# A change to a kernel

A Trainium2 kernel in raw Bass. Each change is traced through the code before it is run; then its result is given, and at the end why.

## The inputs

The reference program's inputs, by name, type and shape:

~~~text
r_dense: float32 [2048, 13]
r_sparse_idx: int32 [2048, 26]
L0_rec_emb_tables: float32 [26, 12500, 64]
L0_rec_dw1: float32 [13, 64]
L0_rec_db1: float32 [64]
L0_rec_dw2: float32 [64, 64]
L0_rec_db2: float32 [64]
L0_rec_ow1: float32 [2079, 512]
L0_rec_ob1: float32 [512]
L0_rec_ow2: float32 [512, 256]
L0_rec_ob2: float32 [256]
L0_rec_ow3: float32 [256, 128]
L0_rec_ob3: float32 [128]
L0_rec_ow4: float32 [128, 1]
L0_rec_ob4: float32 [1]
~~~

## The kernel

This version passes the check below.

~~~python
from contextlib import ExitStack
import numpy as np
import concourse.bass as bass
from concourse import mybir
F32 = mybir.dt.float32
I32 = mybir.dt.int32
U32 = mybir.dt.uint32
U8 = mybir.dt.uint8
ALU = mybir.AluOpType
ACT = mybir.ActivationFunctionType
P = 128
GROUPS = [(0, 4), (4, 8), (8, 12), (12, 13)]
SP_TILES = [2, 4, 5, 7, 8, 10, 12, 13, 15]
ROW_TILES = SP_TILES
SP_ROWS = 32
BATCHES = [(0, 4), (4, 8), (8, 12), (12, 14), (14, 15), (15, 16)]
LAST = BATCHES[-1][0]
LAST_GROUPS = [(0, 4), (4, 8), (8, 10), (10, 12), (12, 13)]
def kernel_body(
    nc: bass.Bass,
    dense_t: bass.AP,
    idx: bass.AP,
    first: bass.AP,
    row_idx: bass.AP,
    table: bass.AP,
    dw1: bass.AP,
    dw2: bass.AP,
    ow1: bass.AP,
    ow1_pairs: bass.AP,
    ow2: bass.AP,
    ow3: bass.AP,
    ow4: bass.AP,
    biases: bass.AP,
    ident: bass.AP,
    out: bass.AP,
    V: int,
):
    ND, B = dense_t.shape
    D = dw1.shape[1]
    H1, H2, H3 = ow1.shape[1], ow2.shape[1], ow3.shape[1]
    TILES = B // P
    ROW_BYTES = 4 * D
    NF = idx.shape[2]
    NP = NF // 2
    SLOTS = NF + 1
    NDELTA = (SLOTS - 1) // 2
    NPAIR = SLOTS * NDELTA
    QUAD = 32
    PC = 3
    PR = ow1_pairs.shape[0] // PC
    M1, M2 = H1 // P, H2 // P
    CHUNK = 512
    RING = 4
    NG = len(GROUPS)
    N = max(b - a for a, b in BATCHES) * P
    SETS = P // QUAD
    HALF = QUAD // 2
    GCOLS = SETS * SLOTS
    assert PR * PC >= NPAIR + 1 and PR <= P and 2 * D == P and H3 == P and H1 == CHUNK and GROUPS[-1][1] == NP
    assert TILES == BATCHES[-1][1] == 16
    with ExitStack() as ctx:
        def sb(name, shape, dt=F32):
            return ctx.enter_context(nc.sbuf_tensor(name, shape, dt))
        def psum(name, shape):
            return ctx.enter_context(nc.psum_tensor(name, shape, F32))
        def sem(name):
            return ctx.enter_context(nc.semaphore(name))
        tr_ps = psum("tr_ps", [P, 2, CHUNK])
        gram_ps = psum("gram_ps", [P, SETS, CHUNK])
        l1_ps = [psum(f"l1_ps{i}", [P, CHUNK]) for i in range(2)]
        first_sb = sb("first_sb", [P, 2, NF], I32)
        idx_raw = sb("idx_raw", [P, TILES, NF], I32)
        wrap = sb("wrap", [P, TILES, NF])
        idx_f = sb("idx_f", [P, TILES, NF])
        rows = sb("rows", [P, TILES, NF], U32)
        row_raw = sb("row_raw", [len(ROW_TILES), P], I32)
        row_wrap = sb("row_wrap", [len(ROW_TILES), P])
        row_f = sb("row_f", [len(ROW_TILES), P])
        row_n = sb("row_n", [len(ROW_TILES), P])
        row_of = sb("row_of", [len(ROW_TILES), P], I32)
        row_pair = sb("row_pair", [P, len(ROW_TILES), 2 * D])
        emb = sb("emb", [P, RING, NP, 2 * D])
        feat = [sb(f"feat{i}", [P, NP, P]) for i in range(2)]
        slots = [sb(f"slots{i}", [P, HALF, SETS, QUAD]) for i in range(2)]
        gram_c = sb("gram_c", [P, QUAD, SLOTS])
        gram_b = [sb(f"gram_b{i}", [P, SLOTS + NDELTA, QUAD]) for i in range(2)]
        pairs_b = [sb(f"pairs_b{i}", [P, PC * PR]) for i in range(2)]
        pairs = [sb(f"pairs{i}", [PR, PC, P]) for i in range(2)]
        dense_sb = sb("dense_sb", [ND, B])
        dense_h = sb("dense_h", [D, B])
        dense_e = sb("dense_e", [D, B])
        dw1_sb = sb("dw1_sb", [ND, D])
        dw2_sb = sb("dw2_sb", [D, D])
        w1_sb = sb("w1_sb", [P, NP, H1])
        w1d_sb = sb("w1d_sb", [D, H1])
        w1p_sb = sb("w1p_sb", [PR, PC, H1])
        w2_sb = sb("w2_sb", [P, M1, H2])
        w3_sb = sb("w3_sb", [P, M2, H3])
        w4_sb = sb("w4_sb", [P, 1])
        bias_sb = sb("bias_sb", [P, 6])
        ident_sb = sb("ident_sb", [P, P])
        h1 = [sb(f"h1_{i}", [P, H1]) for i in range(2)]
        h1t = [sb(f"h1t{i}", [P, M1, N]) for i in range(2)]
        h2 = sb("h2", [P, M2, N])
        h3 = sb("h3", [P, N])
        y = sb("y", [1, B])
        OB2, OB3, DB1, DB2, OB4 = 0, M2, M2 + 1, M2 + 2, M2 + 3
        first_in = sem("first_in")
        idx_in = sem("idx_in")
        dense_w_in = sem("dense_w_in")
        ident_in = sem("ident_in")
        w1_in = [sem(f"w1_in{n}") for n in range(NG)]
        w1x_in = sem("w1x_in")
        w234_in = sem("w234_in")
        gathered = [[sem(f"gathered{r}_{n}") for n in range(NG)] for r in range(RING)]
        row_gathered = [sem(f"row_gathered{i}") for i in range(len(ROW_TILES))]
        row_idx_in = sem("row_idx_in")
        row_step = sem("row_step")
        last_gathered = [sem(f"last_gathered{i}") for i in range(2)]
        out_stored = sem("out_stored")
        idx_step = sem("idx_step")
        rows_in = sem("rows_in")
        consts_in = sem("consts_in")
        dense1_done = sem("dense1_done")
        dense2_done = sem("dense2_done")
        dense_h_ready = sem("dense_h_ready")
        dense_e_ready = sem("dense_e_ready")
        transposed = sem("transposed")
        feat_act = sem("feat_act")
        feat_dve = sem("feat_dve")
        dense_slot = sem("dense_slot")
        slots_act = sem("slots_act")
        slots_dve = sem("slots_dve")
        gram_done = sem("gram_done")
        gram_act = sem("gram_act")
        gram_dve = sem("gram_dve")
        gram_turned = sem("gram_turned")
        gram_ext = sem("gram_ext")
        pairs_picked = sem("pairs_picked")
        pairs_turned = sem("pairs_turned")
        pairs_in = sem("pairs_in")
        l1_done = sem("l1_done")
        h1_ready = sem("h1_ready")
        h1_turned = sem("h1_turned")
        h1t_ready = sem("h1t_ready")
        l2_done = sem("l2_done")
        l3_done = sem("l3_done")
        l4_done = sem("l4_done")
        upper_out = sem("upper_out")
        last_picked = sem("last_picked")
        last_ext = sem("last_ext")
        last_l1 = sem("last_l1")
        last_h1 = sem("last_h1")
        last_l2 = sem("last_l2")
        last_h2 = sem("last_h2")
        last_l3 = sem("last_l3")
        last_h3 = sem("last_h3")
        last_l4 = sem("last_l4")
        last_y = sem("last_y")
        table_bytes = table.bitcast(U8).rearrange("(o v) d -> o (v d)", o=1)
        w1_dram = ow1[D:D + NP * P, :].rearrange("(k p) n -> p k n", p=P)
        def row_numbers(engine, first, count):
            i, p = divmod(first, P)
            return nc.values_load_multi_w_load_instructions(
                row_of[i:i + 1, p:p + count], engines=[engine], min_val=0, max_val=(NF * V - 1) * ROW_BYTES,
                skip_runtime_bounds_check_because="DVE clamps every row number")[1]
        block = ctx.enter_context(nc.Block())
        def end_stage(t):
            if 4 <= t < 12:
                return divmod(t - 4, 4)
            return {12: (2, 0), 13: (2, 2), 14: (3, 2)}.get(t)
        def mid_stages(t):
            return {13: [(2, 1)], 14: [(2, 3), (3, 0), (3, 1)]}.get(t, [])
        def groups(t):
            return LAST_GROUPS if t == LAST else GROUPS
        def out_count(stage):
            return 4 * stage[0] + stage[1] + 1
        def upper_ps(b, s):
            if b == 3 and s < 2:
                return gram_ps[:, 2 + s, :]
            if b == 4:
                return l1_ps[0][:] if s == 1 else gram_ps[:, 3, :]
            return tr_ps[:, 1, :]
        def last_ps(s):
            return l1_ps[0][:] if s == 1 else tr_ps[:, 0 if s == 2 else 1, :]
        def upper_cols(b):
            return (BATCHES[b][1] - BATCHES[b][0]) * P
        @block.sync
        def _(sp):
            sp.dma_start(first_sb[:], first).then_inc(first_in, 16)
            sp.dma_start(ident_sb[:], ident).then_inc(ident_in, 16)
            for n, (a, b) in enumerate(GROUPS):
                sp.dma_start(w1_sb[:, a:b, :], w1_dram[:, a:b, :]).then_inc(w1_in[n], 16)
            sp.dma_start(w1d_sb[:], ow1[0:D, :]).then_inc(w1x_in, 16)
            sp.dma_start(w1p_sb[:], ow1_pairs.rearrange("(c r) n -> r c n", r=PR)).then_inc(w1x_in, 16)
            sp.wait_ge(row_step, 4)
            for i in range(len(SP_TILES)):
                for p in range(0, P, SP_ROWS):
                    r = row_numbers(mybir.EngineType.SP, i * P + p, SP_ROWS)
                    for k in range(SP_ROWS):
                        sp.dma_start(row_pair[p + k:p + k + 1, i, D:2 * D].bitcast(U8),
                                     table_bytes[:, bass.ds(r[k], ROW_BYTES)]).then_inc(row_gathered[i], 16)
            for b, (a, e) in enumerate(BATCHES):
                if a == LAST:
                    sp.wait_ge(last_y, 1)
                else:
                    sp.wait_ge(upper_out, 4 * b + 4)
                sp.dma_start(out[a * P:e * P, :].rearrange("b o -> o b"), y[:, a * P:e * P]).then_inc(out_stored, 16)
            sp.wait_ge(out_stored, 16 * len(BATCHES))
        @block.gpsimd
        def _(pool):
            for t in range(TILES):
                pool.wait_ge(rows_in, min(t, 1) + 1)
                if t >= 1:
                    pool.wait_ge(transposed, (t - 1) * NG + 1)
                for n, (a, b) in enumerate(GROUPS):
                    by_row = n == NG - 1 and t in ROW_TILES
                    for c in range(2 * a, 2 * b - by_row):
                        home = row_pair[:, ROW_TILES.index(t)] if by_row else emb[:, t % RING, c // 2]
                        pool.indirect_dma_start(
                            out=home[:, c % 2 * D:(c % 2 + 1) * D], out_offset=None, in_=table,
                            in_offset=bass.IndirectOffsetOnAxis(ap=rows[:, t, c:c + 1], axis=0),
                        ).then_inc(last_gathered[(c // 2 - a) // 2] if t == LAST and n == 2 else gathered[t % RING][n], 16)
        @block.vector
        def _(dve):
            step = 0
            for a, b in ((0, 1), (1, TILES)):
                if a == 0:
                    dve.wait_ge(first_in, 16)
                    r = first_sb[:, 1:2, :]
                else:
                    dve.wait_ge(idx_in, 16)
                    r = idx_raw[:, a:b, :]
                w, f = wrap[:, a:b, :], idx_f[:, a:b, :]
                base = first_sb[:, 0:1, :].to_broadcast([P, b - a, NF])
                nc.vector.tensor_scalar(w, r, 0.0, float(V), ALU.is_lt, ALU.mult).then_inc(idx_step, 1)
                dve.wait_ge(idx_step, step + 1)
                nc.vector.scalar_tensor_tensor(out=f, in0=r, scalar=float(-V), in1=w,
                                               op0=ALU.max, op1=ALU.add).then_inc(idx_step, 1)
                dve.wait_ge(idx_step, step + 2)
                nc.vector.scalar_tensor_tensor(out=rows[:, a:b, :], in0=f, scalar=float(V - 1), in1=base,
                                               op0=ALU.min, op1=ALU.add).then_inc(rows_in, 1)
                step += 2
            dve.wait_ge(row_idx_in, 16)
            nc.vector.tensor_scalar(row_wrap[:], row_raw[:], 0.0, float(V), ALU.is_lt, ALU.mult).then_inc(row_step, 1)
            dve.wait_ge(row_step, 1)
            nc.vector.scalar_tensor_tensor(out=row_f[:], in0=row_raw[:], scalar=float(-V), in1=row_wrap[:],
                                           op0=ALU.max, op1=ALU.add).then_inc(row_step, 1)
            dve.wait_ge(row_step, 2)
            nc.vector.tensor_scalar(row_n[:], row_f[:], float(V - 1), float((NF - 1) * V),
                                    ALU.min, ALU.add).then_inc(row_step, 1)
            dve.wait_ge(row_step, 3)
            nc.vector.tensor_single_scalar(row_of[:], row_n[:], float(ROW_BYTES), ALU.mult).then_inc(row_step, 1)
            for i in range(2):
                nc.vector.memset(slots[i][:, :, :, SLOTS:QUAD], 0.0).then_inc(consts_in, 1)
                nc.vector.memset(pairs_b[i][:, NPAIR:NPAIR + 1], 1.0).then_inc(consts_in, 1)
                nc.vector.memset(pairs_b[i][:, NPAIR + 1:PC * PR], 0.0).then_inc(consts_in, 1)
            dve.wait_ge(dense_w_in, 4 * 16)
            def evac_features(t, n):
                a, b = groups(t)[n]
                src = tr_ps[:, n % 2, 0:(b - a) * P].rearrange("p (k c) -> p k c", c=P)
                dve.wait_ge(transposed, t * NG + n + 1)
                nc.vector.tensor_copy(feat[t % 2][:, a:b, :], src).then_inc(feat_dve, 1)
            def group_slots(t, n):
                a, b = groups(t)[n]
                dve.wait_ge(transposed, t * NG + n + 1)
                for half, base in ((0, a), (1, NP + a)):
                    src = tr_ps[half * D:(half + 1) * D, n % 2, 0:(b - a) * P].rearrange(
                        "p (k c h j) -> p h j c k", k=b - a, h=2, j=HALF)
                    for h in range(2):
                        last = nc.vector.tensor_copy(slots[t % 2][h * D:(h + 1) * D, :, :, base:base + b - a], src[:, h])
                last.then_inc(slots_dve, 1)
            def pairs_copy(t):
                dve.wait_ge(pairs_turned, t + 1)
                nc.vector.tensor_copy(pairs[t % 2][:], tr_ps[0:PR, 0, 0:PC * P].rearrange(
                    "p (c b) -> p c b", b=P)).then_inc(pairs_in, 1)
            def hidden1_turn(t):
                dve.wait_ge(h1_turned, t + 1)
                b = sum(t >= e for _, e in BATCHES)
                c = (t - BATCHES[b][0]) * P
                nc.vector.tensor_copy(h1t[b % 2][:, :, c:c + P],
                                      l1_ps[t % 2][:].rearrange("p (m b) -> p m b", b=P)).then_inc(h1t_ready, 1)
            def gram_copies(t, half):
                dve.wait_ge(gram_done, 2 * t + half + 1)
                if half == 0 and t >= 1:
                    dve.wait_ge(gram_turned, t)
                for q in (2, 3):
                    rows_q = slice(q * QUAD, (q + 1) * QUAD)
                    src = gram_ps[rows_q, :, 0:SETS * GCOLS].rearrange(
                        "p (h k) (r c g) -> p h k r c g", h=2, r=SETS, c=SETS)[:, :, :, :, q, :]
                    dst = gram_c[rows_q].rearrange("p (h w k r) g -> p h w k r g", h=2, w=2, k=2)[:, :, half]
                    last = nc.vector.tensor_copy(dst, src)
                last.then_inc(gram_dve, 1)
            def turn_gram(t):
                dve.wait_ge(gram_act, 2 * t + 2)
                dve.wait_ge(gram_dve, 2 * t + 2)
                if t >= 2:
                    dve.wait_ge(pairs_picked, t - 1)
                nc.vector.transpose(gram_b[t % 2][:, 0:SLOTS, :],
                                    gram_c[:].rearrange("p i g -> p g i")).then_inc(gram_turned, 1)
            def hidden2(b):
                n = upper_cols(b)
                dve.wait_ge(l2_done, 2 * b + 2)
                nc.vector.tensor_scalar(h2[:, 1, 0:n], upper_ps(b, 1)[:, 0:n], bias_sb[:, OB2 + 1:OB2 + 2], 0.0,
                                        ALU.add, ALU.max).then_inc(upper_out, 1)
            def turn_last_gram():
                dve.wait_ge(gram_done, 2 * LAST + 1)
                src = gram_ps[:, 0:2, :].rearrange("p k (j g) -> p g (k j)", g=QUAD)[:, 0:SLOTS, :]
                nc.vector.transpose(gram_b[LAST % 2][:, 0:SLOTS, :], src).then_inc(gram_turned, 1)
            def pick_high_pairs():
                g = gram_b[LAST % 2]
                dve.wait_ge(gram_turned, LAST + 1)
                nc.vector.tensor_copy(g[:, SLOTS:SLOTS + NDELTA, SLOTS - NDELTA:SLOTS],
                                      g[:, 0:NDELTA, SLOTS - NDELTA:SLOTS]).then_inc(last_ext, 1)
                dve.wait_ge(last_ext, 1)
                flat = g[:].rearrange("p g f -> p (g f)")
                n = NDELTA + 1
                src = bass.AP(tensor=flat.tensor, offset=flat.offset + QUAD + n * (QUAD + 1),
                              ap=[flat.ap[0], [QUAD + 1, SLOTS - n], [QUAD, NDELTA]])
                nc.vector.tensor_copy(pairs_b[LAST % 2][:, n * NDELTA:NPAIR].rearrange("p (s d) -> p s d", d=NDELTA),
                                      src).then_inc(last_picked, 1)
            def last_hidden2():
                dve.wait_ge(last_l2, 2)
                nc.vector.tensor_scalar(h2[:, 1, 0:P], last_ps(1)[:, 0:P], bias_sb[:, OB2 + 1:OB2 + 2], 0.0,
                                        ALU.add, ALU.max).then_inc(last_h2, 1)
            for t in range(LAST):
                if t >= 1:
                    gram_copies(t - 1, 0)
                    if end_stage(t - 1) and end_stage(t - 1)[1] == 1:
                        hidden2(end_stage(t - 1)[0])
                    gram_copies(t - 1, 1)
                    turn_gram(t - 1)
                    pairs_copy(t - 1)
                evac_features(t, 1)
                group_slots(t, 1)
                if t >= 1:
                    hidden1_turn(t - 1)
                for b, s in mid_stages(t):
                    if s == 1:
                        hidden2(b)
                evac_features(t, 3)
                group_slots(t, 3)
            gram_copies(14, 0)
            gram_copies(14, 1)
            turn_gram(14)
            pairs_copy(14)
            evac_features(15, 1)
            group_slots(15, 1)
            hidden1_turn(14)
            hidden2(4)
            evac_features(15, 3)
            group_slots(15, 3)
            group_slots(15, 4)
            evac_features(15, 4)
            turn_last_gram()
            pick_high_pairs()
            pairs_copy(15)
            last_hidden2()
        @block.scalar
        def _(act):
            act.dma_start(idx_raw[:], idx).then_inc(idx_in, 16)
            act.dma_start(bias_sb[:], biases).then_inc(dense_w_in, 16)
            act.dma_start(dense_sb[:], dense_t).then_inc(dense_w_in, 16)
            act.dma_start(dw1_sb[:], dw1).then_inc(dense_w_in, 16)
            act.dma_start(dw2_sb[:], dw2).then_inc(dense_w_in, 16)
            act.dma_start(row_raw[:], row_idx).then_inc(row_idx_in, 16)
            act.wait_ge(dense_w_in, 4 * 16)
            for c in range(B // CHUNK):
                cols = slice(c * CHUNK, (c + 1) * CHUNK)
                act.wait_ge(dense1_done, c + 1)
                nc.scalar.activation(dense_h[:, cols], gram_ps[0:D, c, :], ACT.Relu,
                                     bias=bias_sb[0:D, DB1:DB1 + 1]).then_inc(dense_h_ready, 1)
            for c in range(B // CHUNK):
                cols = slice(c * CHUNK, (c + 1) * CHUNK)
                act.wait_ge(dense2_done, c + 1)
                nc.scalar.activation(dense_e[:, cols], gram_ps[0:D, c, :], ACT.Relu,
                                     bias=bias_sb[0:D, DB2:DB2 + 1]).then_inc(dense_e_ready, 1)
            act.wait_ge(dense_e_ready, B // CHUNK)
            def evac_features(t, n):
                a, b = groups(t)[n]
                src = tr_ps[:, n % 2, 0:(b - a) * P].rearrange("p (k c) -> p k c", c=P)
                act.wait_ge(transposed, t * NG + n + 1)
                nc.scalar.copy(feat[t % 2][:, a:b, :], src).then_inc(feat_act, 1)
            def group_slots(t, n):
                a, b = groups(t)[n]
                for half, base in ((0, a), (1, NP + a)):
                    src = tr_ps[half * D:(half + 1) * D, n % 2, 0:(b - a) * P].rearrange(
                        "p (k c h j) -> p h j c k", k=b - a, h=2, j=HALF)
                    for h in range(2):
                        last = nc.scalar.copy(slots[t % 2][h * D:(h + 1) * D, :, :, base:base + b - a], src[:, h])
                last.then_inc(slots_act, 1)
            def gram_copies(t, half):
                act.wait_ge(gram_done, 2 * t + half + 1)
                if half == 0 and t >= 1:
                    act.wait_ge(gram_turned, t)
                for q in (0, 1):
                    rows_q = slice(q * QUAD, (q + 1) * QUAD)
                    src = gram_ps[rows_q, :, 0:SETS * GCOLS].rearrange(
                        "p (h k) (r c g) -> p h k r c g", h=2, r=SETS, c=SETS)[:, :, :, :, q, :]
                    dst = gram_c[rows_q].rearrange("p (h w k r) g -> p h w k r g", h=2, w=2, k=2)[:, :, half]
                    last = nc.scalar.copy(dst, src)
                last.then_inc(gram_act, 1)
            def pick_pairs(t):
                act.wait_ge(gram_turned, t + 1)
                g = gram_b[t % 2]
                nc.scalar.copy(g[:, SLOTS:SLOTS + NDELTA, SLOTS - NDELTA:SLOTS],
                               g[:, 0:NDELTA, SLOTS - NDELTA:SLOTS]).then_inc(gram_ext, 1)
                act.wait_ge(gram_ext, t + 1)
                flat = g[:].rearrange("p g f -> p (g f)")
                src = bass.AP(tensor=flat.tensor, offset=flat.offset + QUAD,
                              ap=[flat.ap[0], [QUAD + 1, SLOTS], [QUAD, NDELTA]])
                nc.scalar.copy(pairs_b[t % 2][:, 0:NPAIR].rearrange("p (s d) -> p s d", d=NDELTA), src).then_inc(
                    pairs_picked, 1)
            def hidden1(t):
                act.wait_ge(l1_done, t + 1)
                nc.scalar.activation(h1[t % 2][:], l1_ps[t % 2][:], ACT.Relu).then_inc(h1_ready, 1)
            def hidden2(b):
                n = upper_cols(b)
                act.wait_ge(l2_done, 2 * b + 1)
                nc.scalar.activation(h2[:, 0, 0:n], upper_ps(b, 0)[:, 0:n], ACT.Relu,
                                     bias=bias_sb[:, OB2:OB2 + 1]).then_inc(upper_out, 1)
            def hidden3(b):
                n = upper_cols(b)
                act.wait_ge(l3_done, b + 1)
                nc.scalar.activation(h3[:, 0:n], upper_ps(b, 2)[:, 0:n], ACT.Relu,
                                     bias=bias_sb[:, OB3:OB3 + 1]).then_inc(upper_out, 1)
            def result(b):
                n, c = upper_cols(b), BATCHES[b][0] * P
                act.wait_ge(l4_done, b + 1)
                nc.scalar.activation(y[0:1, c:c + n], upper_ps(b, 3)[0:1, 0:n], ACT.Identity,
                                     bias=bias_sb[0:1, OB4:OB4 + 1]).then_inc(upper_out, 1)
            def dense_slots(t):
                src = dense_e[:, t * P:(t + 1) * P].rearrange("p (c h j) -> p h j c", h=2, j=HALF)
                for h in range(2):
                    last = nc.scalar.copy(slots[t % 2][h * D:(h + 1) * D, :, :, NF], src[:, h])
                last.then_inc(dense_slot, 1)
            def upper_act(b, s):
                if s == 0:
                    hidden2(b)
                elif s == 2:
                    hidden3(b)
                elif s == 3:
                    result(b)
            def pick_low_pairs():
                act.wait_ge(gram_turned, LAST + 1)
                flat = gram_b[LAST % 2][:].rearrange("p g f -> p (g f)")
                n = NDELTA + 1
                src = bass.AP(tensor=flat.tensor, offset=flat.offset + QUAD,
                              ap=[flat.ap[0], [QUAD + 1, n], [QUAD, NDELTA]])
                nc.scalar.copy(pairs_b[LAST % 2][:, 0:n * NDELTA].rearrange("p (s d) -> p s d", d=NDELTA),
                               src).then_inc(last_picked, 1)
            def last_hidden1(part):
                m = slice(2 * part, 2 * part + 2)
                act.wait_ge(last_l1, part + 1)
                src = (l1_ps[LAST % 2][:, 0:2 * P], gram_ps[:, 2, 0:2 * P])[part].rearrange("p (m b) -> p m b", b=P)
                nc.scalar.activation(h1t[1][:, m, 0:P], src, ACT.Relu).then_inc(last_h1, 1)
            def last_hidden2():
                act.wait_ge(last_l2, 1)
                nc.scalar.activation(h2[:, 0, 0:P], last_ps(0)[:, 0:P], ACT.Relu,
                                     bias=bias_sb[:, OB2:OB2 + 1]).then_inc(last_h2, 1)
            def last_hidden3():
                act.wait_ge(last_l3, 1)
                nc.scalar.activation(h3[:, 0:P], last_ps(2)[:, 0:P], ACT.Relu,
                                     bias=bias_sb[:, OB3:OB3 + 1]).then_inc(last_h3, 1)
            def last_result():
                act.wait_ge(last_l4, 1)
                nc.scalar.activation(y[0:1, LAST * P:B], last_ps(3)[0:1, 0:P], ACT.Identity,
                                     bias=bias_sb[0:1, OB4:OB4 + 1]).then_inc(last_y, 1)
            for t in range(LAST):
                if t >= 1:
                    gram_copies(t - 1, 0)
                    if end_stage(t - 1):
                        upper_act(*end_stage(t - 1))
                    gram_copies(t - 1, 1)
                evac_features(t, 0)
                group_slots(t, 0)
                if t >= 1:
                    pick_pairs(t - 1)
                    hidden1(t - 1)
                dense_slots(t)
                if t == 0:
                    act.dma_start(w2_sb[:], ow2.rearrange("(k p) n -> p k n", p=P)).then_inc(w234_in, 16)
                    act.dma_start(w3_sb[:], ow3.rearrange("(k p) n -> p k n", p=P)).then_inc(w234_in, 16)
                    act.dma_start(w4_sb[:], ow4).then_inc(w234_in, 16)
                for stage in mid_stages(t):
                    upper_act(*stage)
                evac_features(t, 2)
                group_slots(t, 2)
            gram_copies(14, 0)
            hidden3(3)
            gram_copies(14, 1)
            result(3)
            evac_features(15, 0)
            group_slots(15, 0)
            pick_pairs(14)
            hidden1(14)
            dense_slots(15)
            hidden2(4)
            evac_features(15, 2)
            group_slots(15, 2)
            hidden3(4)
            result(4)
            pick_low_pairs()
            last_hidden1(0)
            last_hidden1(1)
            last_hidden2()
            last_hidden3()
            last_result()
        @block.tensor
        def _(pe):
            pe.addr_align(256, offset=34)
            pe.wait_ge(dense_w_in, 4 * 16)
            for c in range(B // CHUNK):
                nc.tensor.matmul(gram_ps[0:D, c, :], dw1_sb[:], dense_sb[:, c * CHUNK:(c + 1) * CHUNK],
                                 start=True, stop=True).then_inc(dense1_done, 1)
            for c in range(B // CHUNK):
                pe.wait_ge(dense_h_ready, c + 1)
                nc.tensor.matmul(gram_ps[0:D, c, :], dw2_sb[:], dense_h[:, c * CHUNK:(c + 1) * CHUNK],
                                 start=True, stop=True).then_inc(dense2_done, 1)
            pe.wait_ge(ident_in, 16)
            pe.wait_ge(consts_in, 6)
            pe.wait_ge(dense_e_ready, B // CHUNK)
            def transposes(t, n):
                a, b = GROUPS[n]
                if 2 * t + n // 2 > 0:
                    pe.wait_ge((slots_act, slots_dve)[n % 2], 2 * t + n // 2)
                if n == 1 and t >= 1 and end_stage(t - 1):
                    pe.wait_ge(upper_out, out_count(end_stage(t - 1)))
                if n == 2 and t >= 1:
                    pe.wait_ge(pairs_in, t)
                if n == 3 and mid_stages(t):
                    pe.wait_ge(upper_out, out_count(mid_stages(t)[0]))
                fewer = [u for u in ROW_TILES if u % RING == t % RING and u <= t and n == NG - 1]
                pe.wait_ge(gathered[t % RING][n], (t // RING + 1) * 32 * (b - a) - 16 * len(fewer))
                if t in fewer:
                    pe.wait_ge(row_gathered[ROW_TILES.index(t)], 16 * P)
                for k in range(a, b):
                    home = row_pair[:, ROW_TILES.index(t), :] if t in fewer else emb[:, t % RING, k, :]
                    last = nc.tensor.transpose(tr_ps[:, n % 2, (k - a) * P:(k - a + 1) * P], home, ident_sb[:])
                last.then_inc(transposed, 1)
            def last_transposes(n):
                a, b = LAST_GROUPS[n]
                if n in (2, 3):
                    pe.wait_ge(last_gathered[n - 2], 32 * (b - a))
                else:
                    pe.wait_ge(gathered[LAST % RING][3], (LAST // RING + 1) * 32 - 16 * len(
                        [u for u in ROW_TILES if u % RING == LAST % RING]))
                    pe.wait_ge(row_gathered[ROW_TILES.index(LAST)], 16 * P)
                for k in range(a, b):
                    home = row_pair[:, ROW_TILES.index(LAST), :] if n == 4 else emb[:, LAST % RING, k, :]
                    last = nc.tensor.transpose(tr_ps[:, n % 2, (k - a) * P:(k - a + 1) * P], home, ident_sb[:])
                last.then_inc(transposed, 1)
            def turn_pairs(t, evacuated):
                pe.wait_ge(slots_act, evacuated)
                if t == LAST:
                    pe.wait_ge(feat_dve, 2 * LAST + 3)
                    pe.wait_ge(last_picked, 2)
                else:
                    pe.wait_ge(pairs_picked, t + 1)
                for c in range(PC):
                    mm = nc.tensor.transpose(tr_ps[0:PR, 0, c * P:(c + 1) * P],
                                             pairs_b[t % 2][:, c * PR:(c + 1) * PR], ident_sb[:])
                mm.then_inc(pairs_turned, 1)
            def gram(t, half):
                if half == 0:
                    pe.wait_ge(dense_slot, t + 1)
                    pe.wait_ge(slots_act, 2 * t + 2)
                    pe.wait_ge(slots_dve, 2 * t + 2)
                    if t == 14:
                        pe.wait_ge(upper_out, out_count((3, 1)))
                if 2 * t + half > 0:
                    pe.wait_ge(gram_act, 2 * t + half)
                    pe.wait_ge(gram_dve, 2 * t + half)
                for j in range(half * HALF // 2, (half + 1) * HALF // 2):
                    for h in range(2):
                        x = slots[t % 2][h * D:(h + 1) * D, j]
                        bank, r = 2 * h + j // SETS % 2, j % SETS
                        mm = nc.tensor.matmul(gram_ps[:, bank, r * GCOLS:(r + 1) * GCOLS],
                                              x.rearrange("p c f -> p (c f)"), x[:, :, 0:SLOTS],
                                              start=True, stop=True)
                mm.then_inc(gram_done, 1)
            def features1(t, a, b):
                for n in range(a, b):
                    if n == 0:
                        if t == 0:
                            pe.wait_ge(w1x_in, 32)
                            for w in w1_in:
                                pe.wait_ge(w, 16)
                        if t >= 2:
                            pe.wait_ge(h1t_ready, t - 1)
                        nc.tensor.matmul(l1_ps[t % 2][:], dense_e[:, t * P:(t + 1) * P], w1d_sb[:],
                                         start=True, stop=False)
                    else:
                        if n in (1, 9):
                            pe.wait_ge(feat_act, 2 * t + 1 + n // 9)
                        if n in (5, 13):
                            pe.wait_ge(feat_dve, 2 * t + 1 + n // 13)
                        nc.tensor.matmul(l1_ps[t % 2][:], feat[t % 2][:, n - 1, :], w1_sb[:, n - 1, :],
                                         start=False, stop=False)
            def pairs1(t):
                pe.wait_ge(pairs_in, t + 1)
                for c in range(PC):
                    mm = nc.tensor.matmul(l1_ps[t % 2][:], pairs[t % 2][:, c, :], w1p_sb[:, c, :],
                                          start=False, stop=c == PC - 1)
                mm.then_inc(l1_done, 1)
            def turn_hidden1(t):
                pe.wait_ge(h1_ready, t + 1)
                for m in range(M1):
                    mm = nc.tensor.transpose(l1_ps[t % 2][:, m * P:(m + 1) * P], h1[t % 2][:, m * P:(m + 1) * P],
                                             ident_sb[:])
                mm.then_inc(h1_turned, 1)
            def upper(b, s, evacuated):
                n = upper_cols(b)
                pe.wait_ge(slots_dve, evacuated)
                if b + s > 0 and (b, s) not in ((3, 1), (4, 1)):
                    pe.wait_ge(upper_out, 4 * b + s)
                if (b, s) == (3, 0):
                    pe.wait_ge(gram_act, 2 * 13 + 2)
                    pe.wait_ge(gram_dve, 2 * 13 + 2)
                if s == 0:
                    pe.wait_ge(h1t_ready, BATCHES[b][1])
                    if b == 0:
                        pe.wait_ge(w234_in, 48)
                if s in (0, 1):
                    for k in range(M1):
                        mm = nc.tensor.matmul(upper_ps(b, s)[:, 0:n], w2_sb[:, k, s * P:(s + 1) * P], h1t[b % 2][:, k, 0:n],
                                              start=(k == 0), stop=(k == M1 - 1))
                    mm.then_inc(l2_done, 1)
                elif s == 2:
                    for k in range(M2):
                        mm = nc.tensor.matmul(upper_ps(b, s)[:, 0:n], w3_sb[:, k, :], h2[:, k, 0:n],
                                              start=(k == 0), stop=(k == M2 - 1))
                    mm.then_inc(l3_done, 1)
                else:
                    nc.tensor.matmul(upper_ps(b, s)[0:1, 0:n], w4_sb[:], h3[:, 0:n], start=True, stop=True).then_inc(l4_done, 1)
            def last_gram():
                pe.wait_ge(slots_dve, 2 * LAST + 3)
                for j in range(HALF):
                    for c in range(SETS):
                        for h in range(2):
                            x = slots[LAST % 2][h * D:(h + 1) * D, j, c]
                            mm = nc.tensor.matmul(gram_ps[c * QUAD:(c + 1) * QUAD, h, j * QUAD:j * QUAD + SLOTS],
                                                  x, x[:, 0:SLOTS], start=True, stop=True)
                mm.then_inc(gram_done, 1)
            def last_l1_ps(m):
                return (l1_ps[LAST % 2][:], gram_ps[:, 2, :])[m // 2][:, m % 2 * P:(m % 2 + 1) * P]
            def last_features1(a, b):
                for n in range(a, b):
                    if n == 0:
                        pe.wait_ge(h1t_ready, LAST - 1)
                        pe.wait_ge(gram_act, 2 * LAST)
                        pe.wait_ge(gram_dve, 2 * LAST)
                        w, x = w1d_sb[:], dense_e[:, LAST * P:B]
                    else:
                        if n in (1, 9):
                            pe.wait_ge(feat_act, 2 * LAST + 1 + n // 9)
                        if n in (5, 11, 13):
                            pe.wait_ge(feat_dve, 2 * LAST + 1 + n // 11 + n // 13)
                        w, x = w1_sb[:, n - 1, :], feat[LAST % 2][:, n - 1, :]
                    for m in range(M1):
                        nc.tensor.matmul(last_l1_ps(m), w[:, m * P:(m + 1) * P], x,
                                         start=(n == 0 and m % 2 == 0), stop=False)
            def last_pairs1():
                pe.wait_ge(pairs_in, LAST + 1)
                for m in range(M1):
                    for c in range(PC):
                        mm = nc.tensor.matmul(last_l1_ps(m), w1p_sb[:, c, m * P:(m + 1) * P],
                                              pairs[LAST % 2][:, c, :], start=False, stop=c == PC - 1 and m % 2 == 1)
                    if m % 2 == 1:
                        mm.then_inc(last_l1, 1)
            def last_layer2():
                for part in range(2):
                    pe.wait_ge(last_h1, part + 1)
                    for s in range(M2):
                        for k in (2 * part, 2 * part + 1):
                            mm = nc.tensor.matmul(last_ps(s)[:, 0:P], w2_sb[:, k, s * P:(s + 1) * P],
                                                  h1t[1][:, k, 0:P], start=(k == 0), stop=(k == M1 - 1))
                        if part == 1:
                            mm.then_inc(last_l2, 1)
            def last_layer3():
                pe.wait_ge(last_h2, 2)
                for k in range(M2):
                    mm = nc.tensor.matmul(last_ps(2)[:, 0:P], w3_sb[:, k, :], h2[:, k, 0:P],
                                          start=(k == 0), stop=(k == M2 - 1))
                mm.then_inc(last_l3, 1)
            def last_layer4():
                pe.wait_ge(last_h3, 1)
                nc.tensor.matmul(last_ps(3)[0:1, 0:P], w4_sb[:], h3[:, 0:P], start=True, stop=True).then_inc(last_l4, 1)
            for t in range(LAST):
                if t >= 1:
                    gram(t - 1, 1)
                transposes(t, 0)
                features1(t, 0, 5)
                if t >= 1:
                    turn_pairs(t - 1, 2 * t + 1)
                    pairs1(t - 1)
                transposes(t, 1)
                if t >= 1:
                    turn_hidden1(t - 1)
                features1(t, 5, 9)
                for stage in mid_stages(t):
                    upper(*stage, 2 * t + 1)
                transposes(t, 2)
                transposes(t, 3)
                features1(t, 9, 14)
                gram(t, 0)
                if end_stage(t):
                    upper(*end_stage(t), 2 * t + 2)
            gram(14, 1)
            upper(3, 3, 30)
            transposes(15, 0)
            last_features1(0, 5)
            turn_pairs(14, 31)
            pairs1(14)
            pe.wait_ge(upper_out, 16)
            transposes(15, 1)
            turn_hidden1(14)
            last_features1(5, 9)
            upper(4, 0, 31)
            upper(4, 1, 31)
            pe.wait_ge(pairs_in, 15)
            last_transposes(2)
            last_features1(9, 11)
            pe.wait_ge(dense_slot, LAST + 1)
            pe.wait_ge(slots_act, 2 * LAST + 2)
            last_transposes(3)
            upper(4, 2, 31)
            last_transposes(4)
            upper(4, 3, 31)
            last_features1(11, 12)
            last_gram()
            last_features1(12, 14)
            turn_pairs(15, 32)
            last_pairs1()
            last_layer2()
            last_layer3()
            last_layer4()
def pair_rows(slots, deltas, emb_of_slot):
    n = len(emb_of_slot)
    number = {}
    for f in range(n):
        for g in range(f + 1, n):
            number[f, g] = len(number)
    order = []
    for s in range(slots):
        for d in range(1, deltas + 1):
            f, g = emb_of_slot[s], emb_of_slot[(s + d) % slots]
            order.append(number[min(f, g), max(f, g)])
    return order
def kernel(**inputs):
    import numpy as _np
    import concourse.bacc as _bacc
    from concourse import mybir as _mybir
    from concourse.bass_utils import run_bass_kernel_spmd as _run
    x = {k.removeprefix("L0_rec_"): _np.asarray(v) for k, v in inputs.items()}
    NF, V, D = x["emb_tables"].shape
    B = x["r_dense"].shape[0]
    NP, SLOTS = NF // 2, NF + 1
    tiles = B // P
    idx = x["r_sparse_idx"].reshape(tiles, P, NF).transpose(1, 0, 2)
    emb_of_slot = [2 * k + 1 for k in range(NP)] + [2 * k + 2 for k in range(NP)] + [0]
    ow1_pairs = _np.zeros((3 * 118, x["ow1"].shape[1]), _np.float32)
    ow1_pairs[0:351] = x["ow1"][SLOTS * D:][_np.array(pair_rows(SLOTS, NF // 2, emb_of_slot))]
    ow1_pairs[351] = x["ob1"]
    biases = _np.zeros((P, 6), _np.float32)
    biases[:, 0:2] = x["ob2"].reshape(2, P).T
    biases[:, 2] = x["ob3"]
    biases[0:D, 3] = x["db1"]
    biases[0:D, 4] = x["db2"]
    biases[0, 5] = x["ob4"][0]
    base = _np.tile(_np.arange(NF, dtype=_np.int32) * V, (P, 1))
    arrays = {
        "dense_t_dram": x["r_dense"].T,
        "idx_dram": idx,
        "first_dram": _np.stack([base, idx[:, 0]], axis=1),
        "row_idx_dram": _np.stack([idx[:, t, NF - 1] for t in ROW_TILES]),
        "table_dram": x["emb_tables"].reshape(NF * V, D),
        "dw1_dram": x["dw1"],
        "dw2_dram": x["dw2"],
        "ow1_dram": x["ow1"],
        "ow1_pairs_dram": ow1_pairs,
        "ow2_dram": x["ow2"],
        "ow3_dram": x["ow3"],
        "ow4_dram": x["ow4"],
        "biases_dram": biases,
        "ident_dram": _np.eye(P, dtype=_np.float32),
    }
    arrays = {k: _np.ascontiguousarray(v) for k, v in arrays.items()}
    nc = _bacc.Bacc("TRN2", target_bir_lowering=False, num_devices=1)
    args = [nc.dram_tensor(k, a.shape, _mybir.dt.from_np(a.dtype), kind="ExternalInput").ap()
            for k, a in arrays.items()]
    args.append(nc.dram_tensor("out_dram", (B, 1), F32, kind="ExternalOutput").ap())
    kernel_body(nc, *args, V)
    r = _run(nc, [arrays], core_ids=[0])
    return r.results[0]["out_dram"]
~~~

## The check

Each version is built for the chip and then run in the instruction-level simulator with its race detector on. The run must end, and the outputs must be finite and agree with the reference within bounds. A version can fail by a data race, a semaphore race, a deadlock, NaN or inf, wrong values, a read of memory that it has not written, or a refusal by the build. The simulator fills memory that was never written with NaN and refuses most reads of bytes that still belong to an earlier tile. The race detector takes semaphore waits and drains, with what follows from them, as order. Queue order serves between TensorE's matmuls and transposes, except in the row-tile case below; on another engine it does not order a compute instruction's write after an earlier compute instruction's read, whatever the distance. It also counts as data races, when nothing orders them, two engines on one PSUM bank and 32-partition quadrant, reads included; two matmuls from different row tiles of one tiling mode into one bank and quadrant; and two Pool instructions in which different Q7 cores both read or both write the same 16 partitions, the cores being counted from each operand's start partition. A wait on an engine's compute instruction covers its earlier compute instructions. Most reads of SBUF or PSUM bytes last written under another tensor's name are refused, padding included.

## Change 1, to the kernel above

~~~diff
--- before.py
+++ after.py
@@ -147,7 +147,11 @@
         l3_done = sem("l3_done")
         l4_done = sem("l4_done")
         upper_out = sem("upper_out")
-        last_picked = sem("last_picked")
+        last_two = sem("last_two")
+        last_moved = sem("last_moved")
+        last_low = sem("last_low")
+        last_high = sem("last_high")
+        last_pairs_in = [sem(f"last_pairs_in{c}") for c in range(PC)]
         last_ext = sem("last_ext")
         last_l1 = sem("last_l1")
         last_h1 = sem("last_h1")
@@ -183,6 +187,17 @@
             return tr_ps[:, 1, :]
         def last_ps(s):
             return l1_ps[0][:] if s == 1 else tr_ps[:, 0 if s == 2 else 1, :]
+        def two_ps(h, part):
+            return ((tr_ps[:, 1, :], gram_ps[:, 3, :]), (l1_ps[0][:], tr_ps[:, 0, :]))[h][part]
+        def two_move(h, part, q):
+            rows_q = slice(q * QUAD, (q + 1) * QUAD)
+            n = HALF // 2
+            src = two_ps(h, part)[rows_q, 0:n * 2 * SLOTS].rearrange("p (j c g) -> p j c g", c=2, g=SLOTS)[:, :, q - 2, :]
+            dst = gram_ps[rows_q, h, part * n * QUAD:(part + 1) * n * QUAD].rearrange(
+                "p (j g) -> p j g", g=QUAD)[:, :, 0:SLOTS]
+            return dst, src
+        def last_turned(c):
+            return (tr_ps[0:PR, 0, 0:P], tr_ps[0:PR, 1, 0:P], l1_ps[0][0:PR, 0:P])[c]
         def upper_cols(b):
             return (BATCHES[b][1] - BATCHES[b][0]) * P
         @block.sync
@@ -303,8 +318,22 @@
                 dve.wait_ge(l2_done, 2 * b + 2)
                 nc.vector.tensor_scalar(h2[:, 1, 0:n], upper_ps(b, 1)[:, 0:n], bias_sb[:, OB2 + 1:OB2 + 2], 0.0,
                                         ALU.add, ALU.max).then_inc(upper_out, 1)
+            def last_group_slots(n):
+                a, b = groups(LAST)[n]
+                dve.wait_ge(transposed, LAST * NG + n + 1)
+                src = tr_ps[0:D, n % 2, 0:(b - a) * P].rearrange("p (k c h j) -> p h j c k", k=b - a, h=2, j=HALF)
+                for h in range(2):
+                    last = nc.vector.tensor_copy(slots[LAST % 2][h * D:(h + 1) * D, :, :, a:b], src[:, h])
+                last.then_inc(slots_dve, 1)
+            def move_twos():
+                for part in range(2):
+                    dve.wait_ge(last_two, 2 * part + 2)
+                    for h in range(2):
+                        last = nc.vector.tensor_copy(*two_move(h, part, 3))
+                last.then_inc(last_moved, 1)
             def turn_last_gram():
                 dve.wait_ge(gram_done, 2 * LAST + 1)
+                dve.wait_ge(last_moved, 2)
                 src = gram_ps[:, 0:2, :].rearrange("p k (j g) -> p g (k j)", g=QUAD)[:, 0:SLOTS, :]
                 nc.vector.transpose(gram_b[LAST % 2][:, 0:SLOTS, :], src).then_inc(gram_turned, 1)
             def pick_high_pairs():
@@ -318,7 +347,10 @@
                 src = bass.AP(tensor=flat.tensor, offset=flat.offset + QUAD + n * (QUAD + 1),
                               ap=[flat.ap[0], [QUAD + 1, SLOTS - n], [QUAD, NDELTA]])
                 nc.vector.tensor_copy(pairs_b[LAST % 2][:, n * NDELTA:NPAIR].rearrange("p (s d) -> p s d", d=NDELTA),
-                                      src).then_inc(last_picked, 1)
+                                      src).then_inc(last_high, 1)
+            def last_pairs_copy(c):
+                dve.wait_ge(pairs_turned, LAST + 1 + c)
+                nc.vector.tensor_copy(pairs[LAST % 2][:, c, :], last_turned(c)).then_inc(last_pairs_in[c], 1)
             def last_hidden2():
                 dve.wait_ge(last_l2, 2)
                 nc.vector.tensor_scalar(h2[:, 1, 0:P], last_ps(1)[:, 0:P], bias_sb[:, OB2 + 1:OB2 + 2], 0.0,
@@ -350,11 +382,14 @@
             hidden2(4)
             evac_features(15, 3)
             group_slots(15, 3)
-            group_slots(15, 4)
+            last_group_slots(4)
+            dve.wait_ge(slots_act, 2 * LAST + 3)
             evac_features(15, 4)
+            move_twos()
             turn_last_gram()
             pick_high_pairs()
-            pairs_copy(15)
+            last_pairs_copy(0)
+            last_pairs_copy(2)
             last_hidden2()
         @block.scalar
         def _(act):
@@ -441,6 +476,19 @@
                     hidden3(b)
                 elif s == 3:
                     result(b)
+            def last_group_slots(n):
+                a, b = groups(LAST)[n]
+                act.wait_ge(transposed, LAST * NG + n + 1)
+                src = tr_ps[D:2 * D, n % 2, 0:(b - a) * P].rearrange("p (k c h j) -> p h j c k", k=b - a, h=2, j=HALF)
+                for h in range(2):
+                    last = nc.scalar.copy(slots[LAST % 2][h * D:(h + 1) * D, :, :, NP + a:NP + b], src[:, h])
+                last.then_inc(slots_act, 1)
+            def move_twos():
+                for part in range(2):
+                    act.wait_ge(last_two, 2 * part + 2)
+                    for h in range(2):
+                        last = nc.scalar.copy(*two_move(h, part, 2))
+                last.then_inc(last_moved, 1)
             def pick_low_pairs():
                 act.wait_ge(gram_turned, LAST + 1)
                 flat = gram_b[LAST % 2][:].rearrange("p g f -> p (g f)")
@@ -448,7 +496,10 @@
                 src = bass.AP(tensor=flat.tensor, offset=flat.offset + QUAD,
                               ap=[flat.ap[0], [QUAD + 1, n], [QUAD, NDELTA]])
                 nc.scalar.copy(pairs_b[LAST % 2][:, 0:n * NDELTA].rearrange("p (s d) -> p s d", d=NDELTA),
-                               src).then_inc(last_picked, 1)
+                               src).then_inc(last_low, 1)
+            def last_pairs_copy(c):
+                act.wait_ge(pairs_turned, LAST + 1 + c)
+                nc.scalar.copy(pairs[LAST % 2][:, c, :], last_turned(c)).then_inc(last_pairs_in[c], 1)
             def last_hidden1(part):
                 m = slice(2 * part, 2 * part + 2)
                 act.wait_ge(last_l1, part + 1)
@@ -499,10 +550,13 @@
             evac_features(15, 2)
             group_slots(15, 2)
             hidden3(4)
-            result(4)
+            last_group_slots(4)
+            move_twos()
             pick_low_pairs()
+            last_pairs_copy(1)
             last_hidden1(0)
             last_hidden1(1)
+            result(4)
             last_hidden2()
             last_hidden3()
             last_result()
@@ -552,11 +606,7 @@
                 last.then_inc(transposed, 1)
             def turn_pairs(t, evacuated):
                 pe.wait_ge(slots_act, evacuated)
-                if t == LAST:
-                    pe.wait_ge(feat_dve, 2 * LAST + 3)
-                    pe.wait_ge(last_picked, 2)
-                else:
-                    pe.wait_ge(pairs_picked, t + 1)
+                pe.wait_ge(pairs_picked, t + 1)
                 for c in range(PC):
                     mm = nc.tensor.transpose(tr_ps[0:PR, 0, c * P:(c + 1) * P],
                                              pairs_b[t % 2][:, c * PR:(c + 1) * PR], ident_sb[:])
@@ -634,14 +684,38 @@
                 else:
                     nc.tensor.matmul(upper_ps(b, s)[0:1, 0:n], w4_sb[:], h3[:, 0:n], start=True, stop=True).then_inc(l4_done, 1)
             def last_gram():
+                pe.wait_ge(slots_act, 2 * LAST + 3)
                 pe.wait_ge(slots_dve, 2 * LAST + 3)
+                n = HALF // 2
+                for part in range(2):
+                    if part == 0:
+                        pe.wait_ge(feat_dve, 2 * LAST + 2)
+                    else:
+                        pe.wait_ge(feat_dve, 2 * LAST + 3)
+                        pe.wait_ge(upper_out, out_count((4, 2)))
+                    for j in range(n):
+                        for h in range(2):
+                            x = slots[LAST % 2][h * D:(h + 1) * D, part * n + j, 2:4]
+                            mm = nc.tensor.matmul(two_ps(h, part)[2 * QUAD:P, j * 2 * SLOTS:(j + 1) * 2 * SLOTS],
+                                                  x.rearrange("p c f -> p (c f)"), x[:, :, 0:SLOTS],
+                                                  start=True, stop=True)
+                            if j == n - 1:
+                                mm.then_inc(last_two, 1)
                 for j in range(HALF):
-                    for c in range(SETS):
+                    for c in range(2):
                         for h in range(2):
                             x = slots[LAST % 2][h * D:(h + 1) * D, j, c]
                             mm = nc.tensor.matmul(gram_ps[c * QUAD:(c + 1) * QUAD, h, j * QUAD:j * QUAD + SLOTS],
                                                   x, x[:, 0:SLOTS], start=True, stop=True)
                 mm.then_inc(gram_done, 1)
+            def turn_last_pairs():
+                pe.wait_ge(feat_dve, 2 * LAST + 3)
+                pe.wait_ge(last_low, 1)
+                for c in range(PC):
+                    if c == 1:
+                        pe.wait_ge(last_high, 1)
+                    nc.tensor.transpose(last_turned(c), pairs_b[LAST % 2][:, c * PR:(c + 1) * PR],
+                                        ident_sb[:]).then_inc(pairs_turned, 1)
             def last_l1_ps(m):
                 return (l1_ps[LAST % 2][:], gram_ps[:, 2, :])[m // 2][:, m % 2 * P:(m % 2 + 1) * P]
             def last_features1(a, b):
@@ -661,13 +735,13 @@
                         nc.tensor.matmul(last_l1_ps(m), w[:, m * P:(m + 1) * P], x,
                                          start=(n == 0 and m % 2 == 0), stop=False)
             def last_pairs1():
-                pe.wait_ge(pairs_in, LAST + 1)
-                for m in range(M1):
-                    for c in range(PC):
+                for c in range(PC):
+                    pe.wait_ge(last_pairs_in[c], 1)
+                    for m in range(M1):
                         mm = nc.tensor.matmul(last_l1_ps(m), w1p_sb[:, c, m * P:(m + 1) * P],
                                               pairs[LAST % 2][:, c, :], start=False, stop=c == PC - 1 and m % 2 == 1)
-                    if m % 2 == 1:
-                        mm.then_inc(last_l1, 1)
+                        if c == PC - 1 and m % 2 == 1:
+                            mm.then_inc(last_l1, 1)
             def last_layer2():
                 for part in range(2):
                     pe.wait_ge(last_h1, part + 1)
@@ -726,12 +800,12 @@
             last_transposes(3)
             upper(4, 2, 31)
             last_transposes(4)
-            upper(4, 3, 31)
             last_features1(11, 12)
             last_gram()
             last_features1(12, 14)
-            turn_pairs(15, 32)
+            turn_last_pairs()
             last_pairs1()
+            upper(4, 3, 31)
             last_layer2()
             last_layer3()
             last_layer4()
~~~

### Trace

1. The diff, hunk by hunk.
- Semaphores: `last_picked` is replaced by `last_two`, `last_moved`, `last_low`, `last_high`, `last_pairs_in[0..2]`.
- Helpers: `two_ps` maps (h, part) to (0,0) tr_ps bank 1, (0,1) gram_ps bank 3, (1,0) l1_ps[0], (1,1) tr_ps bank 0. `two_move` copies from these into gram_ps bank h, quadrant q. `last_turned` gives tr_ps 0, tr_ps 1, l1_ps[0].
- DVE: `last_group_slots` (partitions 0..63), `move_twos` (q=3), a wait on `last_moved` 2, `last_high`, `last_pairs_copy(0)` and `(2)`, a wait on `slots_act` 33.
- ACT: `last_group_slots` (partitions 64..127), `move_twos` (q=2), `last_low`, `last_pairs_copy(1)`; `result(4)` moves behind `last_hidden1(1)`.
- PE: `turn_pairs` loses its LAST branch; `last_gram` does sets 2 and 3 as 64-partition matmuls; `turn_last_pairs` is new; `last_pairs1` has c outside; `upper(4, 3, 31)` moves behind `last_pairs1`.

2. Counts. `slots_act` gets two per tile, 32 after `group_slots(15, 2)`; the new ACT copy makes 33 = `2 * LAST + 3`. `slots_dve` is 32 after group 3, 33 after `last_group_slots(4)`. `feat_dve`: 31, 32, 33 for groups 1, 3, 4 of tile 15. `transposed` for n=4 is 15·4+5 = 65, given by `last_transposes(4)`. `pairs_turned` is 15 after tile 14; `turn_last_pairs` gives 16, 17, 18, and the copies wait on `LAST + 1 + c` = 16, 17, 18. `last_two` gets 1, 2 at j=7 of part 0 and 3, 4 at j=7 of part 1, in matmul order; the waits are 2 and 4. `last_moved` gets one from each engine and is waited at the full 2. `upper_out` for (4, 2) is 19, from `hidden3(4)`, which precedes the new ACT code. Each wait has one meaning.

3. Group 4 in tr_ps bank 0. DVE reads partitions 0..63, ACT 64..127: different quadrants. `evac_features(15, 4)` reads all 128, and `dve.wait_ge(slots_act, 2 * LAST + 3)` puts it behind ACT's read. Slots 12 and 25 are both written. Closed.

4. The pair matmuls, bank by bank. Shapes: lhsT is 64 × 64 (2 sets × 32), rhs 64 × 54, output partitions 64..127, columns 8·54 = 432 ≤ 512.
- (0,0) tr_ps 1: last reader is DVE group 3, covered by `feat_dve` 32 and `slots_dve` 33.
- (1,0) l1_ps[0]: last reader is DVE `hidden2(4)`, earlier than the `feat_dve` 32 increment.
- (0,1) gram_ps 3: last reader is `hidden3(4)`, covered by `upper_out` 19.
- (1,1) tr_ps 0: `feat_dve` 33 and `slots_act` 33.

Do row tiles share a bank? tr_ps 0 was written by `last_transposes(4)`, whose completion follows from `feat_dve` 33. Row tile h=0 and h=1 always go to different banks. The remaining gram writes banks 0, 1 at partitions 0..63 while the moves write quadrants 2 and 3 of those banks: different quadrants. Values: set c=2 lands at partitions 64..95 with column block `q - 2` = 0, set 3 at 96..127 with block 1, and j·32 matches the old layout. The moves are fp32 PSUM to PSUM with one PSUM input, which is legal.

5. `turn_last_gram` reads banks 0, 1 over `(k j)` and g < 27, all written by matmul or move, behind `gram_done` 31 and `last_moved` 2. Old readers `gram_copies(14, 1)` precede the moves through `gram_act`/`gram_dve` 30, waited by PE in `last_features1`, then `last_two`.

6. `turn_last_pairs`. `last_low` follows `gram_turned` 16, which follows `last_moved` 2, so the moves have finished reading tr_ps 0, tr_ps 1 and l1_ps[0]. Chunk 0 is columns 0..117, inside the low part 0..181; chunks 1, 2 wait on `last_high`. Three banks, three copies, `last_pairs1` waits for each. The group flags in l1_ps[1] and gram_ps 2 are untouched, as no new start lands there.

7. The moved `upper(4, 3, 31)` writes gram_ps bank 3, partition 0, behind `upper_out` 19 and after the moves by step 6. `result(4)` reads it on ACT; `last_layer*` use tr_ps and l1_ps[0], so bank 3 has no later writer. `last_layer2` writes tr_ps 1 and l1_ps[0] after `last_pairs_in[1]` and `[2]`. Is there a cycle? ACT waits on `l4_done` 5 after `last_l1` 2; PE issues (4, 3) right after `last_pairs1`. No cycle.

8. What else did the old position of `upper(4, 3)` order? It reads h3, which ACT writes again later:
`nc.tensor.matmul(upper_ps(b, s)[0:1, 0:n], w4_sb[:], h3[:, 0:n], ...)` against `last_hidden3`. That waits `last_l3`, a later matmul, and `result(4)` already waited on `l4_done` 5. Closed. h2: `upper(4, 2)` is unmoved. The SP store of batch 4 waits `upper_out` 20, still given by `result(4)`.

9. h1t[1] in `last_hidden1` and its PSUM reads. With c outside, `last_l1` 1 comes at c=2, m=1 and 2 at m=3. Part 0 reads l1_ps[1] while PE still writes gram_ps 2: different banks. Part 1 reads gram_ps 2 while PE runs (4, 3) in bank 3. Fine.

10. Row tiles again, gram_ps bank 3 and l1_ps[0]. (0,1) writes with row tile 0 after `upper(4, 2)`, complete through `upper_out` 19. The later writes `last_turned` and `upper(4, 3)` follow by semaphore chains. `last_features1(11, 12)` and `(12, 14)` are full-array matmuls into l1_ps[1] and gram_ps 2, banks that no tiled matmul touches. Within bank h of the remaining gram only row tile h writes.

11. ACT neighbours. `last_group_slots(4)` writes slots[1], last read by `gram(13, 1)`; ACT waited on `gram_done` 30 earlier. `last_pairs_copy(1)` writes pairs[1], last read by `pairs1(13)`, behind `pairs_turned` 17. The removed `last_picked` wait is replaced in full; the removed `pairs_in` 16 wait goes with `pairs_copy(15)`. Does the output start at partition 64 with 64 columns obey the tile rule? Row 0 or 64, column 64, both among 0/32/64/96 as the Trainium skill's "TensorE: Matmul & The Clock Gate" requires. A deadlock check on DVE's `slots_act` 33: ACT needs `l3_done` 5 and `transposed` 65, both issued by PE before `last_gram`, neither depending on DVE's later work.

12. Weighing. No unordered access, miscount or cycle was found. The riskiest new access is the reuse of tr_ps bank 0 by the (1,1) matmuls after two engines read group 4; `pe.wait_ge(feat_dve, 2 * LAST + 3)` and `pe.wait_ge(slots_act, 2 * LAST + 3)` close it. The moves' reads are closed by `dve.wait_ge(last_moved, 2)`. The version is expected to pass.

Verdict before the run: it passes the check (chance of passing: 77 in 100).

### Result

The version passed the check. It also gave the right result on a Trainium2 chip.

## Why change 1 passed

A near version failed with a data race:

~~~text
PsumBankConflict: PSUM bank conflict (core 0): Activation READ(tr_ps) and the earlier DVE READ(tr_ps) both use PSUM bank 1, partitions 64-95, and nothing orders them: the earlier instruction is DVE instruction #282 and engine Activation is only synchronized with DVE instructions through #280.
Prior Instruction I-5299 : DVE TensorCopy wait:S[transposed]>=64 out=[dt.float32@feat1_set+1280:[[1664, 128], [1, 256]]] in=[dt.float32@tr_ps_set+512:[[1024, 128], [1, 256]]]  update:S[feat_dve]++1
Current Instruction I-5804 : ACT TensorCopy wait:S[transposed]>=64 out=[dt.float32@slots1_set+23:[[2048, 64], [32, 64], [1, 2]]] in=[dt.float32@tr_ps_set+66048:[[1024, 64], [1, 16], [32, 4], [128, 2]]] 
~~~

From that version to this one (the hunks that bear on the fault; 6 others are left out):

~~~diff
--- before.py
+++ after.py
@@ -382,8 +382,9 @@
             hidden2(4)
             evac_features(15, 3)
-            last_group_slots(3)
+            group_slots(15, 3)
             last_group_slots(4)
+            dve.wait_ge(slots_act, 2 * LAST + 3)
             evac_features(15, 4)
-            move_fours()
+            move_twos()
             turn_last_gram()
             pick_high_pairs()
@@ -549,8 +550,7 @@
             evac_features(15, 2)
             group_slots(15, 2)
-            last_group_slots(3)
             hidden3(4)
             last_group_slots(4)
-            move_fours()
+            move_twos()
             pick_low_pairs()
             last_pairs_copy(1)
~~~

The fragile place is a `tr_ps` bank read by two engines. The check counts two engines on one PSUM bank and quadrant as a race, reads included. The Trainium skill's "PSUM — Partial Sum Buffer" agrees that read against read collides.

In the near version, I-5299 is DVE's `evac_features(15, 3)`: output `feat1_set+1280` (10·128), bank 1, all 128 partitions. I-5804 is ACT's `last_group_slots(3)`: `tr_ps_set+66048` = 64·1024 + 512, so bank 1 from partition 64, output slot 23 = 13 + 10. Both wait only on `transposed` 64 = 15·4 + 3 + 1, so nothing orders them.

`evac_features(15, 3)` also stands in the passing version. There ACT's `last_group_slots(3)` is gone and DVE runs `group_slots(15, 3)`, so DVE alone reads that group.

Only group 4, in bank 0, is still split: DVE reads partitions 0..63 and ACT 64..127. The 128-partition `evac_features(15, 4)` follows `dve.wait_ge(slots_act, 2 * LAST + 3)`, and 33 is the increment of ACT's `last_group_slots(4)` (30 + 2 + 1). The near version lacks that wait, so it likely had the same conflict in bank 0 (not run).

The trace in hindsight. Step 3 decided it: it found ACT's read of partitions 64..127 against the 128-partition `evac_features(15, 4)` and closed it with `slots_act` 33. The counts of step 2 recount correctly.

Step 10 is false in "banks that no tiled matmul touches". `gram(14, 1)` writes `gram_ps` bank 2 from partitions 64..127 (`bank` = 2h + j // 4 % 2, with h = 1). The n = 0 matmuls of `last_features1` contract over 64 partitions into both banks. The waits on `gram_act` and `gram_dve` 30 in `last_features1` order the former.

The build accepted the 64-partition output at partition 64 (step 11) and the PSUM-to-PSUM moves (step 4), and the chip run gave right values.

To carry over. When the evacuation of a PSUM bank is split between ACT and DVE by partition halves, list every other read of that bank. A full 128-partition copy on one engine needs a wait that orders it with the other engine's read (here the wait on `slots_act` 33), since a shared wait on the producer orders neither reader.
